# Layer norm split between the Vector and Scalar engines, a re-timed prologue, and a redo output buffer that reuses a product tile

A Trainium2 kernel in raw Bass, reviewed for correctness before it was run.

## The reference

~~~python
import numpy as np
import jax
import jax.numpy as jnp
def _softmax(x, axis=-1):
    return jax.nn.softmax(x, axis=axis)
def _gelu(x):
    return jax.nn.gelu(x, approximate=True)
def _silu(x):
    return jax.nn.silu(x)
def _sigmoid(x):
    return jax.nn.sigmoid(x)
def _layernorm(x, axis=-1, eps=1e-05):
    m = jnp.mean(x, axis=axis, keepdims=True)
    v = jnp.var(x, axis=axis, keepdims=True)
    return (x - m) / jnp.sqrt(v + eps)
def _scatter_add(tgt, idx, src, axis=0):
    return tgt.at[idx].add(src)
def _segment_sum(src, seg, n):
    return jax.ops.segment_sum(src, seg, n)
kernel_name = 'mk_adj_preln_d1_adj_r2_ea6dc6'
def setup_inputs(seed: int=0):
    np.random.seed(seed)
    _w = jnp.asarray
    def _rec_inputs():
        import jax
        import jax.numpy as jnp
        _gk = jax.random.key(seed)
        x = 0.0002141 + 1 * jax.random.normal(jax.random.fold_in(_gk, 1), (8192, 128), jnp.float32)
        _a = jax.random.bernoulli(jax.random.fold_in(_gk, 2), 0.000488281, (8192, 8192))
        _af = _a.astype(jnp.float32)
        adj = _af
        return (x, adj)
    x, adj = _rec_inputs()
    def _L0_gnn_setup():
        import jax, jax.numpy as jnp
        import numpy as np
        N = 3072
        IN_F = 128
        OUT_F = 128
        H = 4
        OUT_PER_HEAD = OUT_F // H
        ALPHA = 0.2
        NEG_BIG = -9000000000000000.0
        key = jax.random.key(seed)
        k1, k2, k3, k4 = jax.random.split(key, 4)
        h_mat = jax.random.normal(k1, (N, IN_F), dtype=jnp.float32)
        adj = (jax.random.uniform(k2, (N, N)) < 0.05).astype(jnp.float32)
        weight = jax.random.normal(k3, (IN_F, H * OUT_PER_HEAD), dtype=jnp.float32) * (1.0 / np.sqrt(IN_F))
        att_weight = jax.random.normal(k4, (H, 2 * OUT_PER_HEAD), dtype=jnp.float32) * (1.0 / np.sqrt(OUT_PER_HEAD))
        return {'h_mat': h_mat, 'adj': adj, 'weight': weight, 'att_weight': att_weight}
    _L0_gnn_all = _L0_gnn_setup()
    _L0_gnn_in = {k: v for k, v in _L0_gnn_all.items() if k in ('weight', 'att_weight')}
    del _L0_gnn_all
    return {'x': x, 'adj': adj, 'L0_gnn_weight': _L0_gnn_in['weight'], 'L0_gnn_att_weight': _L0_gnn_in['att_weight']}
def reference(x, adj, L0_gnn_weight, L0_gnn_att_weight):
    import jax
    import jax.numpy as jnp
    def _L0_gnn_ref(h_mat, adj, weight, att_weight):
        import jax, jax.numpy as jnp
        import numpy as np
        N = 3072
        IN_F = 128
        OUT_F = 128
        H = 4
        OUT_PER_HEAD = OUT_F // H
        ALPHA = 0.2
        NEG_BIG = -9000000000000000.0
        n = h_mat.shape[0]
        wh = jnp.matmul(h_mat, weight).reshape(n, H, OUT_PER_HEAD)
        a_src = att_weight[:, :OUT_PER_HEAD]
        a_dst = att_weight[:, OUT_PER_HEAD:]
        logit_parent = jnp.einsum('nhf,hf->nh', wh, a_src)
        logit_child = jnp.einsum('nhf,hf->nh', wh, a_dst)
        e = jax.nn.leaky_relu(logit_parent[:, None, :] + logit_child[None, :, :], ALPHA)
        att = jnp.where(adj[..., None] > 0, e, NEG_BIG)
        att = jax.nn.softmax(att, axis=1)
        h_prime = jnp.einsum('njh,jhf->nhf', att, wh)
        return h_prime.reshape(n, -1)
    h = jnp.maximum(_layernorm(x, axis=-1), 0.0)
    x = x + _L0_gnn_ref(h, adj, L0_gnn_weight, L0_gnn_att_weight)
    return x
_drawn_inputs = setup_inputs
def setup_inputs(seed=0):
    import zlib
    import numpy as np
    out = dict(_drawn_inputs(seed))
    spreads = {}
    factors = {}
    for name, (base, spread) in spreads.items():
        noise = np.random.default_rng([zlib.crc32(name.encode()), seed]).standard_normal(out[name].shape)
        drawn = base * np.exp(spread * noise) if base else spread * noise
        out[name] = jnp.asarray(drawn.astype(out[name].dtype))
    for name, factor in factors.items():
        out[name] = (out[name] * factor).astype(out[name].dtype)
    return out
~~~

## The kernel before

This version passed the check below.

Parts that the change does not touch are left out, as marked.

~~~python
from contextlib import ExitStack
import concourse.bass as bass
from concourse import mybir
ALU = mybir.AluOpType
ACT = mybir.ActivationFunctionType
AX_X = mybir.AxisListType.X
F32 = mybir.dt.float32
BF16 = mybir.dt.bfloat16
I32 = mybir.dt.int32
U32 = mybir.dt.uint32
P = 128
ALPHA = 0.2
EPS = 1e-5
FAR = 3.0e38
FLOOR = -1.0e30
def gat_kernel(nc: bass.Bass, x: bass.AP, adj: bass.AP, weight: bass.AP, att: bass.AP, out: bass.AP):
    N, D = x.shape
    H = att.shape[0]
    DH = D // H
    TILES = N // P
    LISTS = 4
    LAG = 3
    PIECES = 4
    SET = TILES // PIECES
    GROUP = 4
    GROUPS = TILES // GROUP
    BANK = 512
    CHUNK = 2048
    CHUNKS = N // CHUNK
    WORDS = 1024
    BITS = N // WORDS
    POS_BITS = 10
    assert WORDS == 1 << POS_BITS and D == P and POS_BITS + BITS < 24
    PER_CHUNK = CHUNK // WORDS
    QUARTER = 256
    FOUND = 8 * (WORDS // QUARTER)
    SLOTS = 16
    SURE = 8
    ROW = D + H
    assert TILES == LISTS * SLOTS
    AUG = D + 2 * H
    MEAN_ROW = N
    EXP_ONE = 127 + POS_BITS
    table = nc.dram_tensor("table", [N + 1, ROW], F32, kind="Internal").ap()
    x_rows = x.rearrange("(t p) d -> p t d", p=P)
    adj_rows = adj.rearrange("(t p) j -> p t j", p=P)
    out_rows = out.rearrange("(t p) d -> p t d", p=P)
    table_rows = table[0:N, :].rearrange("(t p) c -> p t c", p=P)
    with ExitStack() as ctx:
        def sb(name, shape, dt):
            return ctx.enter_context(nc.sbuf_tensor(name, shape, dt))
        def psum(name, shape):
            return ctx.enter_context(nc.psum_tensor(name, shape, F32))
        def sem(name):
            return ctx.enter_context(nc.semaphore(name))
        x_all = sb("x_all", [P, TILES, D], F32)
        parent = sb("parent", [P, TILES, H], F32)
        eye = sb("eye", [P, P], F32)
# ... lines 59 to 62 left out
        bit_mask = sb("bit_mask", [P, BITS], I32)
        degree_parts = sb("degree_parts", [P, TILES, CHUNKS], F32)
        counted = sb("counted", [P, TILES], F32)
        adj_ring = sb("adj_ring", [P, 2 * CHUNKS, CHUNK], F32)
        edge = [sb(f"edge{b}", [P, N], BF16) for b in range(2)]
        junk = [sb(f"junk{b}", [P, CHUNK], BF16) for b in range(2)]
# ... lines 69 to 87 left out
        exp_inv = sb("exp_inv", [P, H], F32)
        share = sb("share", [P, SLOTS, H], F32)
        product = [sb(f"product{b}", [P, SLOTS, D], F32) for b in range(2)]
        out_stage = [sb(f"out_stage{b}", [P, D], F32) for b in range(2)]
        w_aug = sb("w_aug", [P, AUG], F32)
        att_all = sb("att_all", [P, H, 2, DH], F32)
        w_att = sb("w_att", [P, 2, H, DH], F32)
        stats = sb("stats", [P, TILES, 6], F32)
        mean_sum = sb("mean_sum", [P, TILES], F32)
        mean_gap = sb("mean_gap", [P, TILES], F32)
        spread = sb("spread", [P, TILES], F32)
        mean = sb("mean", [P, TILES], F32)
        var = sb("var", [P, TILES], F32)
        dev = sb("dev", [P, TILES], F32)
        rstd = sb("rstd", [P, TILES], F32)
        normed = [product[u][:, 0:GROUP, :] for u in range(2)]
        h_turned = [product[u][:, GROUP:2 * GROUP, :] for u in range(2)]
        h_sums = sb("h_sums", [P, GROUPS], F32)
        h_mean = sb("h_mean", [P, 1], F32)
        mean_stage = sb("mean_stage", [1, ROW], F32)
        short = sb("short", [P, TILES], F32)
        degree = sb("degree", [P, TILES], F32)
        flags = sb("flags", [1, TILES], I32)
        any_flag = sb("any_flag", [1, 1], I32)
        adj_block = sb("adj_block", [P, P], F32)
        table_block = sb("table_block", [P, ROW], F32)
        mean_all = sb("mean_all", [P, ROW], F32)
        not_edge = sb("not_edge", [P, P], F32)
        logits_block = product[0][:, 0:4, :]
        shares_block = product[0][:, 4:8, :]
        turned_block = product[0][:, 8:12, :]
        block_max = sb("block_max", [P, H], F32)
        block_sum = sb("block_sum", [P, H], F32)
        child_max = sb("child_max", [P, H], F32)
        redo_max = sb("redo_max", [P, H], F32)
        redo_parent = sb("redo_parent", [P, H], F32)
        redo_sum = sb("redo_sum", [P, H], F32)
        redo_inv = sb("redo_inv", [P, H], F32)
        redo_lone = sb("redo_lone", [P, 1], F32)
        redo_acc = sb("redo_acc", [P, H, DH], F32)
        redo_out = sb("redo_out", [P, D], F32)
        words = [psum(f"words{b}", [P, WORDS]) for b in range(2)]
        summed = [psum(f"summed{b}", [P, BANK]) for b in range(2)]
        small = [psum(f"small{b}", [P, BANK]) for b in range(2)]
        waits_passed = {eng.engine: sem(f"waits_passed_{k}")
                        for k, eng in enumerate((nc.vector, nc.gpsimd, nc.sync))}
        x_landed = [sem(f"x_landed{k}") for k in range(PIECES)]
        weights_landed = sem("weights_landed")
        adj_landed = [sem(f"adj_landed{s}") for s in range(2 * CHUNKS)]
        eye_zero = sem("eye_zero")
        eye_made = sem("eye_made")
        pos_zero = sem("pos_zero")
        pos_made = sem("pos_made")
        eye_bits_made = sem("eye_bits_made")
        masks_made = sem("masks_made")
        att_scaled = sem("att_scaled")
        w_aug_made = sem("w_aug_made")
        stats_made = sem("stats_made")
        means_made = sem("means_made")
        gap_squared = sem("gap_squared")
        var_made = sem("var_made")
        dev_made = sem("dev_made")
        rstd_made = sem("rstd_made")
        group_normed = sem("group_normed")
        group_turned = sem("group_turned")
        group_relu = sem("group_relu")
        group_projected = sem("group_projected")
        group_staged = sem("group_staged")
        table_sent = sem("table_sent")
        h_summed = sem("h_summed")
        h_mean_made = sem("h_mean_made")
        mean_projected = sem("mean_projected")
        mean_staged = sem("mean_staged")
        mean_sent = sem("mean_sent")
        chunk_converted = sem("chunk_converted")
        words_packed = sem("words_packed")
        degree_counted = sem("degree_counted")
        words_read = sem("words_read")
        codes_made = sem("codes_made")
# ... lines 167 to 216 left out
        redo_sent = sem("redo_sent")
        def wait(eng, semaphore, value):
            if not isinstance(value, int) or value > 0:
                eng.wait_ge(semaphore, value)
        def wait_apart(eng, semaphore, value):
            if not isinstance(value, int) or value > 0:
                eng.wait_ge(semaphore, value)
                eng.sem_inc(waits_passed[eng.engine], 1)
        def one(tile):
            return bass.ds(tile, 1)
        def at(i, r, lag=0):
# ... lines 228 to 244 left out
        def _(sp):
# ... lines 246 to 251 left out
            def load_tile(t, b):
                for q in range(CHUNKS):
                    s = b * CHUNKS + q
                    wait(sp, chunk_converted, (t - 2) * CHUNKS + q + 1)
                    sp.dma_start(adj_ring[:, s:s + 1, :], adj_rows[:, one(t), q * CHUNK:(q + 1) * CHUNK]) \
                        .then_inc(adj_landed[s], 16)
            load_tile(0, 0)
            load_tile(1, 1)
            with sp.Fori(0, PIECES) as k:
                sp.wait_ge(group_staged, SET // GROUP * k + SET // GROUP)
                sp.dma_start(table_rows[:, bass.ds(SET * k, SET), :], near_all[:, bass.ds(SET * k, SET), :]) \
                    .then_inc(table_sent, 16)
            sp.wait_ge(mean_staged, 1)
            sp.dma_start(table[MEAN_ROW:MEAN_ROW + 1, :], mean_stage[:]).then_inc(mean_sent, 16)
            load_tile(2, 0)
            load_tile(3, 1)
            with sp.Fori(2, TILES // 2) as i:
                for b in range(2):
                    load_tile(2 * i + b, b)
# ... lines 271 to 278 left out
            with sp.If(some > 0):
                sp.dma_start(mean_all[:], table[MEAN_ROW, :].partition_broadcast(P)).then_inc(mean_landed, 16)
                with sp.Fori(0, TILES) as t:
                    flag = sp.value_load(flags[0:1, one(t)], min_val=0, max_val=P)
                    with sp.If(flag > 0):
                        with sp.Fori(0, 2 * TILES) as k:
                            j = k % TILES
                            done = sp.snap(blocks, min_val=0, max_val=2 * TILES * TILES)
                            sp.wait_ge(block_used, done + 1)
                            sp.dma_start(adj_block[:].unsqueeze(1), adj_rows[:, one(t), bass.ds(j * P, P)]) \
                                .then_inc(block_landed, 16)
                            sp.dma_start(table_block[:].unsqueeze(1), table_rows[:, one(j), :]) \
                                .then_inc(block_landed, 16)
                            sp.reg_add(blocks, blocks, 1)
                        again = sp.snap(redone, min_val=0, max_val=TILES)
                        sp.wait_ge(redo_staged, again + 1)
                        sp.dma_start(out_rows[:, one(t), :], redo_out[:].unsqueeze(1)).then_inc(redo_sent, 16)
                        wait_apart(sp, redo_sent, again * 16 + 16)
                        sp.reg_add(redone, redone, 1)
                    with sp.Else():
                        sp.nop()
                    sp.nop()
                sp.nop()
            with sp.Else():
                sp.nop()
            sp.nop()
        @block.gpsimd
        def _(pool):
            nc.gpsimd.memset(eye[:], 0.0).then_inc(eye_zero, 1)
            nc.gpsimd.memset(pos_row[:], 0.0).then_inc(pos_zero, 1)
            pool.wait_ge(eye_zero, 1)
            nc.gpsimd.affine_select(out=eye[:], in_=eye[:], compare_op=ALU.not_equal, fill=1.0, base=0,
# ... lines 311 to 313 left out
            nc.gpsimd.iota(pos_row[0:1, :], [[4, WORDS // 4], [0, 4]], base=0, channel_multiplier=0,
                           allow_small_or_imprecise_dtypes=True).then_inc(pos_made, 1)
            pool.wait_ge(pos_made, 1)
            nc.gpsimd.iota(pos_row[32:33, :], [[0, WORDS // 4], [1, 4]], base=0, channel_multiplier=0,
                           allow_small_or_imprecise_dtypes=True).then_inc(pos_made, 1)
            pool.wait_ge(pos_made, 2)
            pool.wait_ge(table_sent, 16 * PIECES)
            pool.wait_ge(mean_sent, 16)
            def gather_slot(k, s):
                pool.indirect_dma_start(near[k][:, s, :], None, table,
                                        bass.IndirectOffsetOnAxis(ap=index[k][:, s:s + 1].bitcast(U32), axis=0),
                                        bounds_check=MEAN_ROW, oob_is_err=False).then_inc(gathered[k], 16)
            def gather(i, r):
                t, k, _ = at(i, r)
# ... lines 328 to 334 left out
                    with pool.If(longest > s):
                        gather_slot(k, s)
                    with pool.Else():
                        pool.inc_swdge_sem([gathered[k]], [16])
            for r in range(LISTS):
                gather(0, r)
            with pool.Fori(1, TILES // LISTS) as i:
                for r in range(LISTS):
                    gather(i, r)
        @block.scalar
        def _(act):
            def deviation(k):
                act.wait_ge(var_made, k + 1)
                nc.scalar.activation(dev[:, k * SET:(k + 1) * SET], var[:, k * SET:(k + 1) * SET], ACT.Sqrt) \
                    .then_inc(dev_made, 1)
            def relu_group(g, u):
                act.wait_ge(group_turned, g + 1)
                wait(act, group_projected, g - 1)
                nc.scalar.activation(h_turned[u].rearrange("p a d -> p (a d)"), summed[u][:], ACT.Relu,
                                     accum_out=h_sums[:, one(g)]).then_inc(group_relu, 1)
            def stage_group(g, u):
                act.wait_ge(group_projected, g + 1)
                nc.scalar.activation(near_all[:, bass.ds(GROUP * g, GROUP), :].rearrange("p (k a) c -> p k a c", k=2), projected(u)[:, :, :, 0:ROW],
                                     ACT.Copy)
                nc.scalar.activation(parent[:, bass.ds(GROUP * g, GROUP), :].rearrange("p (k a) h -> p k a h", k=2),
                                     projected(u)[:, :, :, ROW:AUG], ACT.Copy).then_inc(group_staged, 1)
            def group_pair(i):
                relu_group(2 * i + 1, 1)
                stage_group(2 * i, 0)
                relu_group(2 * i + 2, 0)
                stage_group(2 * i + 1, 1)
            deviation(0)
            relu_group(0, 0)
            group_pair(0)
            for k in range(1, PIECES):
                deviation(k)
                with act.Fori((k - 1) * SET // GROUP // 2 + 1, k * SET // GROUP // 2 + 1) as i:
                    group_pair(i)
            relu_group(GROUPS - 1, 1)
            for u in range(2):
                stage_group(GROUPS - 2 + u, u)
            def count_chunk(t, b, q):
                act.wait_ge(chunk_converted, t * CHUNKS + q + 1)
                wait(act, degree_counted, t * CHUNKS + q - 1)
                nc.scalar.activation(junk[q % 2][:], edge[b][:, q * CHUNK:(q + 1) * CHUNK], ACT.Copy,
                                     accum_out=degree_parts[:, one(t), q]).then_inc(degree_counted, 1)
            def keep_count(t, b):
                act.wait_ge(used_counted, t + 1)
                nc.scalar.activation(counted[:, one(t)], n_used[b][:], ACT.Copy).then_inc(count_kept, 1)
            def exponentials(t):
                act.wait_ge(logit_shifted, t + 1)
                nc.scalar.activation(expd[:], logit[:], ACT.Exp).then_inc(exp_made, 1)
            def send_out(t, b, before):
                act.wait_ge(tile_summed, t + 1)
                wait(act, out_sent[b], 16 * before)
                nc.scalar.activation(out_stage[b][:], summed[b][:, 0:D], ACT.Copy).then_inc(out_staged, 1)
                act.wait_ge(out_staged, t + 1)
                act.dma_start(out_rows[:, one(t), :], out_stage[b][:].unsqueeze(1)).then_inc(out_sent[b], 16)
            def step(i, r):
                t, k, _ = at(i, r, LAG)
# ... lines 395 to 397 left out
                if is_tile(t):
                    keep_count(t, k % 2)
                    for q in range(CHUNKS):
                        count_chunk(t, k % 2, q)
                t, k, n = at(i, r, LAG + 1)
# ... lines 403 to 429 left out
        def _(dve):
# ... lines 431 to 439 left out
            for c in range(BITS):
                done = nc.vector.tensor_scalar(eye_bits[:, c, :], eye[:], float(1 << (POS_BITS + c)), None, ALU.mult)
            done.then_inc(eye_bits_made, 1)
            dve.wait_ge(weights_landed, 32)
            for k, side in enumerate((1, 0)):
                nc.vector.tensor_tensor(w_att[:, k], w_aug[:, 0:D].rearrange("p (h f) -> p h f", h=H),
                                        att_all[:, :, side, :], ALU.mult).then_inc(att_scaled, 1)
            dve.wait_ge(att_scaled, 2)
            nc.vector.tensor_reduce(w_aug[:, D:AUG], w_att[:].rearrange("p k h f -> p (k h) f"), AX_X,
                                    ALU.add).then_inc(w_aug_made, 1)
            def row_stats(k):
                dve.wait_ge(x_landed[k], 16)
                with dve.Fori(k * SET // 8, (k + 1) * SET // 8) as i:
                    for r in range(8):
                        nc.vector.bn_stats(stats[:, one(8 * i + r), :].squeeze(1),
                                           x_all[:, one(8 * i + r), :].squeeze(1)).then_inc(stats_made, 1)
            def row_variances(k):
                of = slice(k * SET, (k + 1) * SET)
                dve.wait_ge(stats_made, (k + 1) * SET)
                nc.vector.tensor_tensor(mean_sum[:, of], stats[:, of, 1], stats[:, of, 4], ALU.add)
                nc.vector.tensor_tensor(mean_gap[:, of], stats[:, of, 1], stats[:, of, 4], ALU.subtract)
                nc.vector.tensor_tensor(spread[:, of], stats[:, of, 2], stats[:, of, 5], ALU.add) \
                    .then_inc(means_made, 1)
                dve.wait_ge(means_made, k + 1)
                nc.vector.tensor_scalar(mean[:, of], mean_sum[:, of], 0.5, None, ALU.mult)
                nc.vector.scalar_tensor_tensor(mean_gap[:, of], mean_gap[:, of], 0.25, mean_gap[:, of], ALU.mult,
                                               ALU.mult)
                nc.vector.tensor_scalar(spread[:, of], spread[:, of], 1.0 / D, EPS, ALU.mult, ALU.add) \
                    .then_inc(gap_squared, 1)
                dve.wait_ge(gap_squared, k + 1)
                nc.vector.tensor_tensor(var[:, of], spread[:, of], mean_gap[:, of], ALU.add).then_inc(var_made, 1)
            def row_scales(k):
                of = slice(k * SET, (k + 1) * SET)
                dve.wait_ge(dev_made, k + 1)
                nc.vector.reciprocal(rstd[:, of], dev[:, of]).then_inc(rstd_made, 1)
            def normalise(g, u):
                wait(dve, group_turned, g - 1)
                for a in range(GROUP):
                    t = GROUP * g + a
                    done = nc.vector.tensor_scalar(normed[u][:, a, :], x_all[:, one(t), :].squeeze(1),
                                                   mean[:, one(t)], rstd[:, one(t)], ALU.subtract, ALU.mult)
                done.then_inc(group_normed, 1)
            def convert(t, b, before, chunks):
                for q in chunks:
                    s = b * CHUNKS + q
                    dve.wait_ge(adj_landed[s], 16 * before + 16)
                    if q == 0:
                        wait(dve, words_packed, t - 1)
                        wait(dve, degree_counted, (t - 1) * CHUNKS)
                    nc.vector.tensor_scalar(edge[b][:, q * CHUNK:(q + 1) * CHUNK], adj_ring[:, s, :], 0.0, None,
                                            ALU.is_gt).then_inc(chunk_converted, 1)
            row_stats(0)
            row_variances(0)
            for k in range(PIECES):
                if k + 1 < PIECES:
                    row_stats(k + 1)
                row_scales(k)
                if k + 1 < PIECES:
                    row_variances(k + 1)
                dve.wait_ge(rstd_made, k + 1)
                if k == 0:
                    normalise(0, 0)
                    normalise(1, 1)
                    first = 1
                else:
                    first = k * SET // GROUP // 2
                with dve.Fori(first, (k + 1) * SET // GROUP // 2) as i:
                    for u in range(2):
                        normalise(2 * i + u, u)
                if k == 2:
                    convert(0, 0, 0, range(CHUNKS))
            dve.wait_ge(group_relu, GROUPS)
            nc.vector.tensor_reduce(h_mean[:], h_sums[:], AX_X, ALU.add).then_inc(h_summed, 1)
            dve.wait_ge(h_summed, 1)
            nc.vector.tensor_scalar(h_mean[:], h_mean[:], 1.0 / N, None, ALU.mult).then_inc(h_mean_made, 1)
            dve.wait_ge(mean_projected, 1)
            nc.vector.tensor_copy(mean_stage[:], small[0][0:1, 0:ROW]).then_inc(mean_staged, 1)
            convert(1, 1, 0, range(CHUNKS))
            def find_words(t, b):
                wait_apart(dve, words_packed, t + 1)
                for f in range(WORDS // QUARTER):
                    done = nc.vector.max(words_found[:, 8 * f:8 * f + 8], words[b][:, f * QUARTER:(f + 1) * QUARTER])
                done.then_inc(words_read, 1)
            def find_codes(t):
                dve.wait_ge(words_read, t + 1)
                nc.vector.tensor_tensor(codes[:], words_found[:].unsqueeze(2).to_broadcast([P, FOUND, BITS]),
                                        bit_mask[:].unsqueeze(1).to_broadcast([P, FOUND, BITS]),
                                        ALU.bitwise_and).then_inc(codes_made, 1)
            def find_first8(t, b):
                wait_apart(dve, codes_made, t + 1)
                nc.vector.max(top[b][:, 0:8], codes[:]).then_inc(top8_made, 1)
            def remove_first8(t, b):
                wait_apart(dve, top8_made, t + 1)
                nc.vector.match_replace(codes_left[:], top[b][:, 0:8], codes[:], 0.0).then_inc(top8_removed, 1)
            def find_next8(t, b):
                wait_apart(dve, top8_removed, t + 1)
                nc.vector.max(top[b][:, 8:16], codes_left[:]).then_inc(top16_made, 1)
            def count_used(t, b):
                dve.wait_ge(top16_made, t + 1)
                wait(dve, count_turned, t - 1)
                wait(dve, count_kept, t - 1)
                nc.vector.tensor_scalar(used[:], top[b][:], float(WORDS), None, ALU.is_ge, ALU.add,
                                        accum_out=n_used[b][:]).then_inc(used_counted, 1)
                nc.vector.tensor_scalar(lone[:], top[b][:, 0:1], float(WORDS), float(1 << (POS_BITS + BITS)),
                                        ALU.is_lt, ALU.mult).then_inc(lone_made, 1)
            def place_lone(t, b):
                dve.wait_ge(lone_made, t + 1)
                nc.vector.tensor_tensor(top[b][:, 0:1], top[b][:, 0:1], lone[:], ALU.max).then_inc(top_final, 1)
            def split_codes(t, b, k):
                dve.wait_ge(top_final, t + 1)
# ... lines 550 to 562 left out
            def find_longest(t, b, k):
                dve.wait_ge(count_turned, t + 1)
                nc.vector.tensor_reduce(most[k][:], small[b][0:1, 0:P], AX_X, ALU.max).then_inc(most_ready, 1)
            def over_slots(per_head):
                return per_head.unsqueeze(1).to_broadcast([P, SLOTS, H])
# ... lines 568 to 594 left out
            def make_shares(t):
                dve.wait_ge(exp_inverted, t + 1)
                nc.vector.tensor_tensor(share[:], expd[:], over_slots(exp_inv[:]), ALU.mult).then_inc(share_made, 1)
            def multiply(t, k):
                b = k % 2
                dve.wait_ge(share_made, t + 1)
                wait(dve, tile_summed, t - 1)
                nc.vector.tensor_tensor(product[b][:].rearrange("p s (h f) -> p s h f", h=H),
                                        near[k][:, :, 0:D].rearrange("p s (h f) -> p s h f", h=H),
# ... lines 604 to 660 left out
            every_step(dve, step)
            dve.wait_ge(degree_counted, TILES * CHUNKS)
            dve.wait_ge(count_kept, TILES)
            nc.vector.tensor_reduce(degree[:], degree_parts[:], AX_X, ALU.add).then_inc(degree_summed, 1)
# ... lines 665 to 667 left out
            nc.vector.tensor_copy(flags[:], small[0][0:1, 0:TILES]).then_inc(flags_made, 1)
            nc.vector.tensor_reduce(any_flag[:], small[0][0:1, 0:TILES], AX_X, ALU.max).then_inc(flags_made, 1)
            dve.wait_ge(flags_made, 2)
            some = dve.value_load(any_flag[0:1, 0:1], min_val=0, max_val=P)
# ... lines 672 to 688 left out
            with dve.If(some > 0):
                nc.vector.memset(block_max[:], 0.0).then_inc(block_used, 1)
                dve.wait_ge(mean_landed, 16)
                with dve.Fori(0, TILES) as t:
                    flag = dve.value_load(flags[0:1, one(t)], min_val=0, max_val=P)
                    with dve.If(flag > 0):
# ... lines 695 to 697 left out
                        nc.vector.memset(redo_acc[:], 0.0)
                        nc.vector.tensor_copy(redo_parent[:].unsqueeze(1), parent[:, one(t), :]).then_inc(redo_begun, 1)
                        wait_apart(dve, redo_begun, again + 1)
                        with dve.Fori(0, TILES):
# ... lines 702 to 705 left out
                            nc.vector.scalar_tensor_tensor(logits_block, off_edges(), FAR, spread_child, ALU.mult,
                                                           ALU.add).then_inc(child_masked, 1)
                            dve.wait_ge(child_masked, first + 1)
                            nc.vector.tensor_reduce(block_max[:], logits_block, AX_X, ALU.max).then_inc(block_maxed, 1)
                            dve.wait_ge(block_maxed, first + 1)
                            nc.vector.tensor_tensor(child_max[:], child_max[:], block_max[:], ALU.max) \
                                .then_inc(block_used, 1)
# ... lines 713 to 724 left out
                        with dve.Fori(0, TILES):
# ... lines 726 to 731 left out
                            nc.vector.scalar_tensor_tensor(logits_block, logits_block, ALPHA, logits_block, ALU.mult,
                                                           ALU.max).then_inc(pair_leaky, 1)
                            dve.wait_ge(pair_leaky, second + 1)
                            nc.vector.tensor_tensor(logits_block, logits_block, over_columns(redo_max[:]),
                                                    ALU.subtract).then_inc(pair_shifted, 1)
                            dve.wait_ge(pair_shifted, second + 1)
                            dve.wait_ge(edges_marked, done + 1)
                            nc.vector.scalar_tensor_tensor(logits_block, off_edges(), FAR, logits_block, ALU.mult,
                                                           ALU.add).then_inc(pair_masked, 1)
                            dve.wait_ge(pair_exp, second + 1)
# ... lines 742 to 753 left out
                            dve.reg_add(rounds, rounds, 1)
                        nc.vector.tensor_scalar(redo_lone[:], redo_sum[:, 0:1], 0.0, None, ALU.is_le) \
                            .then_inc(redo_end_step, 1)
                        dve.wait_ge(redo_end_step, again * 4 + 1)
                        nc.vector.tensor_scalar(redo_sum[:], redo_sum[:], redo_lone[:], None, ALU.add)
                        nc.vector.scalar_tensor_tensor(redo_acc[:].rearrange("p h f -> p (h f)"), mean_all[:, 0:D],
                                                       redo_lone[:], redo_acc[:].rearrange("p h f -> p (h f)"),
                                                       ALU.mult, ALU.add).then_inc(redo_end_step, 1)
                        dve.wait_ge(redo_end_step, again * 4 + 2)
                        nc.vector.reciprocal(redo_inv[:], redo_sum[:]).then_inc(redo_end_step, 1)
                        dve.wait_ge(redo_end_step, again * 4 + 3)
                        nc.vector.tensor_tensor(redo_acc[:], redo_acc[:],
                                                redo_inv[:].unsqueeze(2).to_broadcast([P, H, DH]), ALU.mult) \
                            .then_inc(redo_end_step, 1)
                        dve.wait_ge(redo_end_step, again * 4 + 4)
                        nc.vector.tensor_tensor(redo_out[:].unsqueeze(1),
                                                redo_acc[:].rearrange("p h f -> p (h f)").unsqueeze(1),
                                                x_all[:, one(t), :], ALU.add).then_inc(redo_staged, 1)
                        wait_apart(dve, redo_staged, again + 1)
                        dve.reg_add(redone, redone, 1)
                    with dve.Else():
                        dve.nop()
                    dve.nop()
                dve.nop()
            with dve.Else():
                dve.nop()
            dve.nop()
        @block.tensor
        def _(pe):
            def turn_group(g, u):
                pe.wait_ge(group_normed, g + 1)
                wait(pe, group_relu, g - 1)
                for a in range(GROUP):
                    done = nc.tensor.transpose(summed[u][:, a * P:(a + 1) * P], normed[u][:, a, :], eye[:])
                done.then_inc(group_turned, 1)
            def project_group(g, u):
                pe.wait_ge(group_relu, g + 1)
                wait(pe, group_staged, g - 1)
                for a in range(GROUP):
                    done = nc.tensor.matmul(projected(u)[:, a // 2, a % 2, :], h_turned[u][:, a, :], w_aug[:],
                                            start=True, stop=True)
                done.then_inc(group_projected, 1)
            def group_pair(i):
                turn_group(2 * i + 1, 1)
                project_group(2 * i, 0)
                turn_group(2 * i + 2, 0)
# ... lines 800 to 802 left out
            turn_group(0, 0)
            group_pair(0)
            with pe.Fori(1, GROUPS // 2 - 1) as i:
                group_pair(i)
            turn_group(GROUPS - 1, 1)
            for u in range(2):
                project_group(GROUPS - 2 + u, u)
            pe.wait_ge(h_mean_made, 1)
            nc.tensor.matmul(small[0][0:1, 0:ROW], h_mean[:], w_aug[:, 0:ROW], start=True, stop=True) \
                .then_inc(mean_projected, 1)
            def pack(t, b):
                wait(pe, words_read, t - 1)
                for h in range(WORDS // BANK):
                    nc.tensor.matmul(words[b][:, h * BANK:(h + 1) * BANK], pos_weight[:],
                                     pos_row[:, h * BANK:(h + 1) * BANK], start=True, stop=False)
                for q in range(CHUNKS):
                    pe.wait_ge(chunk_converted, t * CHUNKS + q + 1)
                    for k in range(PER_CHUNK):
                        c = q * PER_CHUNK + k
# ... lines 822 to 826 left out
            def turn_count(t, b):
                pe.wait_ge(used_counted, t + 1)
                wait(pe, most_ready, t - 1)
                nc.tensor.matmul(small[b][0:1, 0:P], n_used[b][:], eye[:], start=True, stop=True) \
                    .then_inc(count_turned, 1)
            def add_up(t, b):
                pe.wait_ge(product_made, t + 1)
                wait(pe, out_staged, t - 1)
                nc.tensor.matmul(summed[b][:, 0:D], eye[:], x_all[:, one(t), :].squeeze(1), start=True, stop=False)
                for s in range(SLOTS):
# ... lines 837 to 851 left out
            pe.wait_ge(eye_bits_made, 1)
            pe.wait_ge(group_staged, GROUPS)
            pe.wait_ge(mean_staged, 1)
            every_step(pe, step)
# ... lines 856 to 866 left out
            def spread(done):
                pe.wait_ge(block_landed, done * 32 + 32)
                for h in range(H):
                    last = nc.tensor.matmul(summed[0][:, h * P:(h + 1) * P],
                                            table_block[:, D + h:D + h + 1].to_broadcast([P, P]), eye[:],
                                            start=True, stop=True)
                last.then_inc(child_spread, 1)
            with pe.If(some > 0):
                with pe.Fori(0, TILES) as t:
                    flag = pe.value_load(flags[0:1, one(t)], min_val=0, max_val=P)
                    with pe.If(flag > 0):
# ... lines 878 to 880 left out
                        with pe.Fori(0, TILES):
# ... lines 882 to 884 left out
                            for h in range(H):
                                last = nc.tensor.transpose(summed[1][:, h * P:(h + 1) * P], shares_block[:, h, :],
                                                           eye[:])
                            last.then_inc(pair_turned, 1)
                            pe.wait_ge(pair_copied, second + 1)
                            for h in range(H):
                                last = nc.tensor.matmul(small[0][:, h * DH:(h + 1) * DH], turned_block[:, h, :],
                                                        table_block[:, h * DH:(h + 1) * DH], start=True, stop=True)
                            last.then_inc(pair_applied, 1)
                            pe.reg_add(blocks, blocks, 1)
                            pe.reg_add(rounds, rounds, 1)
# ... lines 896 to 903 left out
_INS = ["x", "adj", "L0_gnn_weight", "L0_gnn_att_weight"]
_OUT = ((8192, 128), "float32")
def kernel(**inputs):
# ... lines 907 to 912 left out
    for name in _INS:
        a = _np.ascontiguousarray(inputs[name])
        arrays[f"in_{name}_dram"] = a
        args.append(nc.dram_tensor(f"in_{name}_dram", a.shape, _mybir.dt.from_np(a.dtype), kind="ExternalInput").ap())
    shape, dtype = _OUT
    args.append(nc.dram_tensor("out_0_dram", shape, _mybir.dt.from_np(_np.dtype(dtype)), kind="ExternalOutput").ap())
# ... lines 919 to 922 left out
~~~

## The change

The prologue normalises 64 row tiles in groups of four before they are transposed and projected. The change leaves one tile of each group on the Vector engine and moves the other three to the Scalar engine, as `Identity` with `scale=rstd` and a new per-row `bias=shift`, where shift is -mean * rstd. The order of statistics, scales and normalisation is rearranged so that both engines stay one piece or one group ahead of the transposes. To make room in SBUF, `redo_out` becomes a slice of `product[1]`.

~~~diff
--- before.py
+++ after.py
@@ -23,8 +23,9 @@
     PIECES = 4
     SET = TILES // PIECES
     GROUP = 4
     GROUPS = TILES // GROUP
+    BY_VECTOR = 1
     BANK = 512
     CHUNK = 2048
     CHUNKS = N // CHUNK
     WORDS = 1024
@@ -99,8 +100,9 @@
         mean = sb("mean", [P, TILES], F32)
         var = sb("var", [P, TILES], F32)
         dev = sb("dev", [P, TILES], F32)
         rstd = sb("rstd", [P, TILES], F32)
+        shift = sb("shift", [P, TILES], F32)
         normed = [product[u][:, 0:GROUP, :] for u in range(2)]
         h_turned = [product[u][:, GROUP:2 * GROUP, :] for u in range(2)]
         h_sums = sb("h_sums", [P, GROUPS], F32)
         h_mean = sb("h_mean", [P, 1], F32)
@@ -124,9 +126,9 @@
         redo_sum = sb("redo_sum", [P, H], F32)
         redo_inv = sb("redo_inv", [P, H], F32)
         redo_lone = sb("redo_lone", [P, 1], F32)
         redo_acc = sb("redo_acc", [P, H, DH], F32)
-        redo_out = sb("redo_out", [P, D], F32)
+        redo_out = product[1][:, 0, :]
         words = [psum(f"words{b}", [P, WORDS]) for b in range(2)]
         summed = [psum(f"summed{b}", [P, BANK]) for b in range(2)]
         small = [psum(f"small{b}", [P, BANK]) for b in range(2)]
         waits_passed = {eng.engine: sem(f"waits_passed_{k}")
@@ -147,9 +149,11 @@
         gap_squared = sem("gap_squared")
         var_made = sem("var_made")
         dev_made = sem("dev_made")
         rstd_made = sem("rstd_made")
-        group_normed = sem("group_normed")
+        shift_made = sem("shift_made")
+        vector_normed = sem("vector_normed")
+        scalar_normed = sem("scalar_normed")
         group_turned = sem("group_turned")
         group_relu = sem("group_relu")
         group_projected = sem("group_projected")
         group_staged = sem("group_staged")
@@ -291,9 +295,9 @@
                                 .then_inc(block_landed, 16)
                             sp.reg_add(blocks, blocks, 1)
                         again = sp.snap(redone, min_val=0, max_val=TILES)
                         sp.wait_ge(redo_staged, again + 1)
-                        sp.dma_start(out_rows[:, one(t), :], redo_out[:].unsqueeze(1)).then_inc(redo_sent, 16)
+                        sp.dma_start(out_rows[:, one(t), :], redo_out.unsqueeze(1)).then_inc(redo_sent, 16)
                         wait_apart(sp, redo_sent, again * 16 + 16)
                         sp.reg_add(redone, redone, 1)
                     with sp.Else():
                         sp.nop()
@@ -346,8 +350,15 @@
             def deviation(k):
                 act.wait_ge(var_made, k + 1)
                 nc.scalar.activation(dev[:, k * SET:(k + 1) * SET], var[:, k * SET:(k + 1) * SET], ACT.Sqrt) \
                     .then_inc(dev_made, 1)
+            def normalise(g, u):
+                wait(act, group_turned, g - 1)
+                for a in range(BY_VECTOR, GROUP):
+                    t = GROUP * g + a
+                    done = nc.scalar.activation(normed[u][:, a, :], x_all[:, one(t), :].squeeze(1), ACT.Identity,
+                                                bias=shift[:, one(t)], scale=rstd[:, one(t)])
+                done.then_inc(scalar_normed, 1)
             def relu_group(g, u):
                 act.wait_ge(group_turned, g + 1)
                 wait(act, group_projected, g - 1)
                 nc.scalar.activation(h_turned[u].rearrange("p a d -> p (a d)"), summed[u][:], ACT.Relu,
@@ -357,20 +368,31 @@
                 nc.scalar.activation(near_all[:, bass.ds(GROUP * g, GROUP), :].rearrange("p (k a) c -> p k a c", k=2), projected(u)[:, :, :, 0:ROW],
                                      ACT.Copy)
                 nc.scalar.activation(parent[:, bass.ds(GROUP * g, GROUP), :].rearrange("p (k a) h -> p k a h", k=2),
                                      projected(u)[:, :, :, ROW:AUG], ACT.Copy).then_inc(group_staged, 1)
-            def group_pair(i):
+            def group_pair(i, last=False):
                 relu_group(2 * i + 1, 1)
+                normalise(2 * i + 3, 1)
                 stage_group(2 * i, 0)
                 relu_group(2 * i + 2, 0)
+                if not last:
+                    normalise(2 * i + 4, 0)
                 stage_group(2 * i + 1, 1)
             deviation(0)
+            act.wait_ge(shift_made, 1)
+            normalise(0, 0)
+            normalise(1, 1)
             relu_group(0, 0)
-            group_pair(0)
+            normalise(2, 0)
             for k in range(1, PIECES):
                 deviation(k)
-                with act.Fori((k - 1) * SET // GROUP // 2 + 1, k * SET // GROUP // 2 + 1) as i:
+                act.wait_ge(shift_made, k + 1)
+                for i in range(2 * k - 2, 2 * k) if k == 1 else ():
                     group_pair(i)
+                if k > 1:
+                    with act.Fori(2 * k - 2, 2 * k) as i:
+                        group_pair(i)
+            group_pair(GROUPS // 2 - 2, last=True)
             relu_group(GROUPS - 1, 1)
             for u in range(2):
                 stage_group(GROUPS - 2 + u, u)
             def count_chunk(t, b, q):
@@ -471,15 +493,18 @@
             def row_scales(k):
                 of = slice(k * SET, (k + 1) * SET)
                 dve.wait_ge(dev_made, k + 1)
                 nc.vector.reciprocal(rstd[:, of], dev[:, of]).then_inc(rstd_made, 1)
+                dve.wait_ge(rstd_made, k + 1)
+                nc.vector.scalar_tensor_tensor(shift[:, of], mean[:, of], -1.0, rstd[:, of], ALU.mult, ALU.mult) \
+                    .then_inc(shift_made, 1)
             def normalise(g, u):
                 wait(dve, group_turned, g - 1)
-                for a in range(GROUP):
+                for a in range(BY_VECTOR):
                     t = GROUP * g + a
                     done = nc.vector.tensor_scalar(normed[u][:, a, :], x_all[:, one(t), :].squeeze(1),
                                                    mean[:, one(t)], rstd[:, one(t)], ALU.subtract, ALU.mult)
-                done.then_inc(group_normed, 1)
+                done.then_inc(vector_normed, 1)
             def convert(t, b, before, chunks):
                 for q in chunks:
                     s = b * CHUNKS + q
                     dve.wait_ge(adj_landed[s], 16 * before + 16)
@@ -487,28 +512,24 @@
                         wait(dve, words_packed, t - 1)
                         wait(dve, degree_counted, (t - 1) * CHUNKS)
                     nc.vector.tensor_scalar(edge[b][:, q * CHUNK:(q + 1) * CHUNK], adj_ring[:, s, :], 0.0, None,
                                             ALU.is_gt).then_inc(chunk_converted, 1)
-            row_stats(0)
-            row_variances(0)
-            for k in range(PIECES):
-                if k + 1 < PIECES:
-                    row_stats(k + 1)
-                row_scales(k)
-                if k + 1 < PIECES:
-                    row_variances(k + 1)
-                dve.wait_ge(rstd_made, k + 1)
-                if k == 0:
+            for k in range(PIECES + 1):
+                if k < PIECES:
+                    row_stats(k)
+                    row_variances(k)
+                if k == 1:
+                    dve.wait_ge(shift_made, k)
                     normalise(0, 0)
                     normalise(1, 1)
-                    first = 1
-                else:
-                    first = k * SET // GROUP // 2
-                with dve.Fori(first, (k + 1) * SET // GROUP // 2) as i:
-                    for u in range(2):
-                        normalise(2 * i + u, u)
-                if k == 2:
-                    convert(0, 0, 0, range(CHUNKS))
+                if k > 0:
+                    dve.wait_ge(shift_made, k)
+                    with dve.Fori(max(1, (k - 1) * SET // GROUP // 2), k * SET // GROUP // 2) as i:
+                        for u in range(2):
+                            normalise(2 * i + u, u)
+                if k < PIECES:
+                    row_scales(k)
+            convert(0, 0, 0, range(CHUNKS))
             dve.wait_ge(group_relu, GROUPS)
             nc.vector.tensor_reduce(h_mean[:], h_sums[:], AX_X, ALU.add).then_inc(h_summed, 1)
             dve.wait_ge(h_summed, 1)
             nc.vector.tensor_scalar(h_mean[:], h_mean[:], 1.0 / N, None, ALU.mult).then_inc(h_mean_made, 1)
@@ -765,9 +786,9 @@
                         nc.vector.tensor_tensor(redo_acc[:], redo_acc[:],
                                                 redo_inv[:].unsqueeze(2).to_broadcast([P, H, DH]), ALU.mult) \
                             .then_inc(redo_end_step, 1)
                         dve.wait_ge(redo_end_step, again * 4 + 4)
-                        nc.vector.tensor_tensor(redo_out[:].unsqueeze(1),
+                        nc.vector.tensor_tensor(redo_out.unsqueeze(1),
                                                 redo_acc[:].rearrange("p h f -> p (h f)").unsqueeze(1),
                                                 x_all[:, one(t), :], ALU.add).then_inc(redo_staged, 1)
                         wait_apart(dve, redo_staged, again + 1)
                         dve.reg_add(redone, redone, 1)
@@ -780,9 +801,10 @@
             dve.nop()
         @block.tensor
         def _(pe):
             def turn_group(g, u):
-                pe.wait_ge(group_normed, g + 1)
+                pe.wait_ge(vector_normed, g + 1)
+                pe.wait_ge(scalar_normed, g + 1)
                 wait(pe, group_relu, g - 1)
                 for a in range(GROUP):
                     done = nc.tensor.transpose(summed[u][:, a * P:(a + 1) * P], normed[u][:, a, :], eye[:])
                 done.then_inc(group_turned, 1)
~~~

## The check

The check is the build for the chip, then a run in the instruction-level simulator with its race detector on. The run must end, and the outputs must be finite and agree with the reference within bounds. The ways it can end:

A. it passes
B. a data race: two accesses to the same memory (SBUF, PSUM or DRAM) that nothing orders, a PSUM bank conflict among them
C. a semaphore race: a wait that different increments can meet, or an increment or clear that is not ordered with a wait and can change what the wait sees
D. deadlock or hang: instructions wait on each other for ever, whether the build finds the cycle, the simulator stops, or the run times out
E. NaN or inf turns up in an output or on the way
F. wrong values: finite, but they differ from the reference by more than the check allows
G. a read of memory that was never written or still holds another tile's data, or an access out of bounds
H. the build refuses the kernel: no space, an operand or instruction that the hardware rules do not allow, or a check of the builder such as low-precision accumulation
I. the chip stops the program with an error

## The review, before the run

The numbers used are TILES 64, SET 16, GROUP 4, GROUPS 16 and PIECES 4. Each piece therefore holds four groups, or two pairs.

**Deadlock between ACT, DVE and PE (the largest risk).** ACT now waits for `shift_made`, DVE for `dev_made` and `group_turned`, and PE for both normalisers.
- Piece 0: DVE makes var, ACT makes dev, DVE makes rstd and shift. ACT then runs normalise 0 and 1, relu 0 and normalise 2. relu 0 needs turn 0, which needs `vector_normed` 1. DVE supplies that at k=1, right after `row_variances(1)`.
- ACT `deviation(1)` needs `var_made` 2, which is issued before any DVE normalise. ACT then waits for `shift_made` 2. DVE must first pass normalise 3, which needs `group_turned` 2. Turn 1 needs `scalar_normed` 2, already given.
- k=2: ACT stands at `shift_made` 3 after pairs 0 and 1, with `scalar_normed` 7 and `group_relu` 5. DVE normalise 7 needs `group_turned` 6. Turn 5 needs 6, 6 and relu 4, and all are available.
- k=3: ACT stands after pairs 2 and 3, with `scalar_normed` 11 and relu 9. DVE normalise 11 needs turn 9, which needs 10, 10 and relu 8. This is met.
- k=4: DVE runs groups 12 to 15, and ACT no longer waits on scales.

No cycle remains. Moving `convert(0, ...)` after the loop is harmless, because nothing in the prologue waits for `chunk_converted`.

**Counts.**
- ACT normalises 0, 1 and 2, then 2i+3 and 2i+4 for i = 0 to 5, then 15 with `last=True`. That is 16 groups in order, so `scalar_normed` reaches 16.
- DVE does 0 and 1, then Fori(1,2), (2,4), (4,6) and (6,8), which also gives 16.
- PE waits for g+1 on both semaphores. Each semaphore has a single incrementing engine.

**Scales ready for the right piece.** Group 4 is first touched in pair 0, after `shift_made` 2. Group 8 is touched in pair 2, after 3. Group 12 is touched in pair 4, after 4. `shift` is issued after `dve.wait_ge(rstd_made, k + 1)`, so waiting for shift also covers rstd. `mean` is covered by the `gap_squared` wait.

**x_all read by ACT.** DVE waits `x_landed[k]` before its statistics. ACT follows through `var_made` and `shift_made`. PE already relied on a transitive order of this kind for `x_all`.

**normed[u].** DVE writes slot 0 and ACT writes slots 1 to 3, which are disjoint bytes. Both wait `group_turned` at g-1, so the transposes of group g-2 have finished reading. PE waits for both writers. The increment on the last of three activations follows the same form as `stage_group`.

**Later reuse of product.** `multiply` on DVE comes after `group_relu` 16 and `mean_projected`. These order it after every ACT write, every transpose and every projection.

**redo_out in product[1].** The redo blocks for logits, shares and turned data all lie in `product[0]`. The last reader of `product[1]` is PE's `add_up` of tile 63. PE reaches redo work only after that, and DVE waits for PE's redo semaphores before it writes. Between redone tiles, SP waits `redo_sent` before loading the next blocks, and DVE's next write depends on those blocks. `redo_out` is now already an access pattern, and both visible uses dropped `[:]`.

**Space.** `shift` adds 256 bytes per partition and the old `redo_out` frees 512. Two semaphores are added net.

**Numerics.** x * rstd - mean * rstd differs from (x - mean) * rstd only by fp32 rounding, since the mean is near zero. The Trainium skill's "ScalarE: Activation LUTs" page allows scale and bias as per-partition pointers. The adjacency selection is untouched.

**Least trusted place.** ACT's `normalise` inside `act.Fori` uses register offsets on the input, bias and scale together. DVE's `tensor_scalar` already used three such operands, and ACT already used a register offset for `accum_out`, but this exact ACT form is new here. A remaining `group_normed` in an omitted line would also break the build, though that is unlikely.

Chances: A 86%, B 4%, C 1%, D 3%, E 0.5%, F 1%, G 0.5%, H 3.5%, I 0.5%.

Forecast: A.

## The result

The version passed the check.

## An earlier try

An earlier version of this change was refused by the build:

~~~text
AssertionError: ran out of SBUF while allocating tensor redo_out (dt.float32[128, 128]); need 512B, have 480B (base=228864, top=229344)
  line 941, in kernel: gat_kernel(nc, *args)
  line 130, in gat_kernel: redo_out = sb("redo_out", [P, D], F32)
  line 52, in sb: return ctx.enter_context(nc.sbuf_tensor(name, shape, dt))
~~~

From that version to this one:

~~~diff
--- before.py
+++ after.py
@@ -121,19 +121,19 @@
         block_max = sb("block_max", [P, H], F32)
         block_sum = sb("block_sum", [P, H], F32)
         child_max = sb("child_max", [P, H], F32)
         redo_max = sb("redo_max", [P, H], F32)
         redo_parent = sb("redo_parent", [P, H], F32)
         redo_sum = sb("redo_sum", [P, H], F32)
         redo_inv = sb("redo_inv", [P, H], F32)
         redo_lone = sb("redo_lone", [P, 1], F32)
         redo_acc = sb("redo_acc", [P, H, DH], F32)
-        redo_out = sb("redo_out", [P, D], F32)
+        redo_out = product[1][:, 0, :]
         words = [psum(f"words{b}", [P, WORDS]) for b in range(2)]
         summed = [psum(f"summed{b}", [P, BANK]) for b in range(2)]
         small = [psum(f"small{b}", [P, BANK]) for b in range(2)]
         waits_passed = {eng.engine: sem(f"waits_passed_{k}")
                         for k, eng in enumerate((nc.vector, nc.gpsimd, nc.sync))}
         x_landed = [sem(f"x_landed{k}") for k in range(PIECES)]
         weights_landed = sem("weights_landed")
         adj_landed = [sem(f"adj_landed{s}") for s in range(2 * CHUNKS)]
         eye_zero = sem("eye_zero")
@@ -290,19 +290,19 @@
                             done = sp.snap(blocks, min_val=0, max_val=2 * TILES * TILES)
                             sp.wait_ge(block_used, done + 1)
                             sp.dma_start(adj_block[:].unsqueeze(1), adj_rows[:, one(t), bass.ds(j * P, P)]) \
                                 .then_inc(block_landed, 16)
                             sp.dma_start(table_block[:].unsqueeze(1), table_rows[:, one(j), :]) \
                                 .then_inc(block_landed, 16)
                             sp.reg_add(blocks, blocks, 1)
                         again = sp.snap(redone, min_val=0, max_val=TILES)
                         sp.wait_ge(redo_staged, again + 1)
-                        sp.dma_start(out_rows[:, one(t), :], redo_out[:].unsqueeze(1)).then_inc(redo_sent, 16)
+                        sp.dma_start(out_rows[:, one(t), :], redo_out.unsqueeze(1)).then_inc(redo_sent, 16)
                         wait_apart(sp, redo_sent, again * 16 + 16)
                         sp.reg_add(redone, redone, 1)
                     with sp.Else():
                         sp.nop()
                     sp.nop()
                 sp.nop()
             with sp.Else():
                 sp.nop()
             sp.nop()
@@ -781,19 +781,19 @@
                                                        redo_lone[:], redo_acc[:].rearrange("p h f -> p (h f)"),
                                                        ALU.mult, ALU.add).then_inc(redo_end_step, 1)
                         dve.wait_ge(redo_end_step, again * 4 + 2)
                         nc.vector.reciprocal(redo_inv[:], redo_sum[:]).then_inc(redo_end_step, 1)
                         dve.wait_ge(redo_end_step, again * 4 + 3)
                         nc.vector.tensor_tensor(redo_acc[:], redo_acc[:],
                                                 redo_inv[:].unsqueeze(2).to_broadcast([P, H, DH]), ALU.mult) \
                             .then_inc(redo_end_step, 1)
                         dve.wait_ge(redo_end_step, again * 4 + 4)
-                        nc.vector.tensor_tensor(redo_out[:].unsqueeze(1),
+                        nc.vector.tensor_tensor(redo_out.unsqueeze(1),
                                                 redo_acc[:].rearrange("p h f -> p (h f)").unsqueeze(1),
                                                 x_all[:, one(t), :], ALU.add).then_inc(redo_staged, 1)
                         wait_apart(dve, redo_staged, again + 1)
                         dve.reg_add(redone, redone, 1)
                     with dve.Else():
                         dve.nop()
                     dve.nop()
                 dve.nop()
             with dve.Else():
~~~

## Why

**Space.** The earlier try settles this. The printed difference between it and this version touches only `redo_out`, so `shift` was already in it. The build stopped with "need 512B, have 480B". `shift` takes 64 × 4 = 256 bytes per partition, and the kernel came out 32 bytes short. `redo_out = product[1][:, 0, :]` needs no new space. That refusal came during allocation, so it says nothing about the ordering.

**Two writers of one group.** DVE writes slot 0 of `normed[u]` and ACT writes slots 1 to 3. PE waits for both: `pe.wait_ge(vector_normed, g + 1)` and `pe.wait_ge(scalar_normed, g + 1)`. Each semaphore is incremented by one engine, once per group, 16 times in all.

A shared semaphore waited at 2(g + 1) would have been wrong. DVE's `normalise(0, 0)` and `normalise(1, 1)` have no effective `group_turned` wait, so they alone could release the first transpose (not run).

**Reuse of normed.** Both engines use `group_turned` at g - 1, so group g - 2 has left the buffer. On ACT these waits cannot add a block inside `group_pair`. `relu_group(2 * i + 1, 1)` has already waited for the count that `normalise(2 * i + 3, 1)` needs, and `relu_group(2 * i + 2, 0)` for the one that `normalise(2 * i + 4, 0)` needs.

**Scales for the right piece.** ACT's normalise waits only for its buffer. What orders the scales is `act.wait_ge(shift_made, k + 1)` before each block of pairs. With pairs 2k-2 and 2k-1, block k normalises groups 4k-1 to 4k+2, all in piece k or earlier.

The old range gave pairs 1 and 2 to k = 1. Pair 2 would then have normalised group 8, which belongs to piece 2, with only `shift_made` 2 awaited. Its `rstd` and `shift` would have been read before `row_scales(2)` makes them, since that waits for `deviation(2)`, which ACT issues only after the block (not run). `last=True` likewise stops a normalise of group 16, whose tiles lie past the 64 of `x_all`.

Since `shift` is issued after `dve.wait_ge(rstd_made, k + 1)`, one wait covers both operands.

**No cycle.** Before ACT waits for `shift_made` k + 1, it has normalised through group 4k-2 and finished relu through group 4k-4. DVE comes to `row_scales(k)` after normalising through group 4k-1, which needs turns through group 4k-3. Those turns need ACT's share through 4k-3 and relu through 4k-5. ACT is one group ahead on each count. PE's projections ahead of those turns, through group 4k-5, are done too, since ACT has staged that far. So DVE reaches `row_scales(k)` while ACT waits. `deviation(k)` needs `var_made` k + 1, which DVE issues before it normalises group 4k-4.

**The moved `convert`.** ACT and PE wait for `chunk_converted` only after their prologues. SP does so only in `load_tile(2, 0)` and later, after `mean_staged`.

**`redo_out` in `product[1]`.** The three redo blocks lie in `product[0]`. Between redone tiles SP holds `wait_apart(sp, redo_sent, again * 16 + 16)` before it loads further blocks, and DVE's work on the next tile needs those blocks.

**Numerics.** x · rstd - mean · rstd is the same value up to fp32 rounding, which stays small here because the row means are near zero, and the outputs agreed within bounds.

**Not settled.** The redo branch runs only if `some > 0`, and no printed result says whether the checked input took it. If it did not, the new home of `redo_out` was built but not exercised. Some waits that order it after the last read of `product[1]` lie in left-out lines. Nothing shown measures whether the prologue became faster.

## On a chip

The pass does not show that the prologue is faster on a chip: the Trainium skill's "ScalarE: Activation LUTs" page gives an activation a fixed cost, with about 93 ns more for each per-partition pointer operand, and the new activations carry two. If the checked input never reached the redo branch, a chip run that does would be the first test of the `redo_out` slice; this rests on the code alone.

## The review in hindsight

The forecast was right. The deciding step was the count at each point where ACT stands at `shift_made` ("scalar_normed 7 and group_relu 5", then "scalar_normed 11 and relu 9") set against what DVE's next normalise needs. That closed the deadlock with numbers. The piece check ("Group 8 is touched in pair 2, after 3") closed the read of the scales before they are made. The doubt about pointer bias and scale inside `act.Fori` was answered by the build and run.

One step stood on less than it claimed. "DVE waits for PE's redo semaphores before it writes" was stated as fact without a line. The increments such as `pair_applied` are printed, but the matching DVE waits are not, so it should have been marked as an inference. The review also did not ask whether the check reaches the redo branch at all. Its space line gave the right 256 and 512 bytes, though not how little was free.

## What to carry to other kernels

When one writer of a tile becomes two engines, give each engine its own semaphore and make the reader wait for both counts. When a producer is moved ahead of its loop, recompute which piece its operands belong to at each trip, and check that the wait in front covers that piece. Add up the bytes per partition before adding even a small tile: 256 bytes here left an earlier try 32 bytes short. A slice of a dead buffer can make the room; check that its last reads and writes are ordered before the new writer, and that nothing uses the old tile afterwards.
